# A change to a kernel

A Trainium2 kernel in Tile for eight cores. Each change is traced through the code before it is run; then its result is given, and at the end why.

## The inputs

From the reference program:

~~~python
kernel_name = 'mk_adj_preln_d1_adj_r2_a31870'
_drawn_inputs = setup_float32
def setup_float32(seed: int=0):
    np.random.seed(seed)
    _w = jnp.asarray
    def _rec_inputs():
        import jax
        import jax.numpy as jnp
        _gk = jax.random.key(0)
        x = -0.001547 + 1.001 * jax.random.normal(jax.random.fold_in(_gk, 1), (1354, 64), jnp.float32)
        _w = (1.0 + jnp.arange(1354, dtype=jnp.float32)) ** (-0.5)
        _w = _w / _w.mean()
        _pij = jnp.clip(0.0118168 * _w[:, None] * _w[None, :], 0.0, 1.0)
        _a = jax.random.uniform(jax.random.fold_in(_gk, 2), (1354, 1354)) < _pij
        _a = jnp.logical_or(_a, jnp.eye(1354, dtype=bool))
        _af = _a.astype(jnp.float32)
        _af = _af * jax.random.uniform(jax.random.fold_in(_gk, 3), (1354, 1354), jnp.float32, 0.05, 1)
        adj = _af
        return (x, adj)
    x, adj = _rec_inputs()
    def _L0_gnn_setup():
        import jax, jax.numpy as jnp
        import numpy as np
        def _laplacian(A):
            d = jnp.sum(A, axis=-1)
            dinv = 1.0 / jnp.sqrt(d)
            return A * dinv[:, None] * dinv[None, :]
        def _poly(A, theta):
            t = jax.nn.sigmoid(theta)
            N = A.shape[-1]
            P = jnp.eye(N, dtype=A.dtype)
            seg = P
            for i in range(theta.shape[0]):
                seg = seg @ A
                P = P + seg * t[i]
            return P
        key = jax.random.key(0)
        k1, k2, k3, k4 = jax.random.split(key, 4)
        N, DIN, DOUT, K_CHEB = (2048, 64, 64, 2)
        return {'x': jax.random.normal(k1, (N, DIN), dtype=jnp.float32), 'A': jax.random.uniform(k2, (N, N), dtype=jnp.float32), 'theta': jax.random.normal(k3, (K_CHEB,), dtype=jnp.float32), 'W': jax.random.normal(k4, (DOUT, DIN), dtype=jnp.float32) / np.float32(np.sqrt(DIN)), 'b': jnp.zeros((DOUT,), dtype=jnp.float32), 'k': 4}
    _L0_gnn_all = _L0_gnn_setup()
    _L0_gnn_in = {k: v for k, v in _L0_gnn_all.items() if k in ('theta', 'W', 'b')}
    del _L0_gnn_all
    return {'x': x, 'adj': adj, 'L0_gnn_theta': _L0_gnn_in['theta'], 'L0_gnn_W': _L0_gnn_in['W'], 'L0_gnn_b': _L0_gnn_in['b']}
def setup_float32(seed=0):
    import zlib
    import numpy as np
    out = dict(_drawn_inputs(seed))
    spreads = {'L0_gnn_b': (0.0, 0.1)}
    factors = {'L0_gnn_theta': 64.0}
    for name, (base, spread) in spreads.items():
        noise = np.random.default_rng([zlib.crc32(name.encode()), seed]).standard_normal(out[name].shape)
        drawn = base * np.exp(spread * noise) if base else spread * noise
        out[name] = jnp.asarray(drawn.astype(out[name].dtype))
    for name, factor in factors.items():
        out[name] = (out[name] * factor).astype(out[name].dtype)
    return out
def setup_inputs():
    return {k: jnp.asarray(v).astype(jnp.bfloat16) for k, v in setup_float32(0).items()}
~~~

## The kernel

This version passes the check below.

~~~python
import numpy as np
import ml_dtypes
import concourse.bass as bass
from concourse import mybir
F32 = mybir.dt.float32
BF = mybir.dt.bfloat16
AL = mybir.AluOpType
AF = mybir.ActivationFunctionType
AX = mybir.AxisListType
N = 1354
NT = 11
B2 = 1018
KP = [128] * 8 + [112] * 3
BC = [512, 512, 330]
SWD = [256, 256, 224]
def input_shard_spec():
    return {}
def kernel(tc, ins, outs):
    nc = tc.nc
    x, A, theta, W, b = (ins[k] for k in ("x", "adj", "L0_gnn_theta", "L0_gnn_W", "L0_gnn_b"))
    out = outs[0]
    bf = ml_dtypes.bfloat16
    ident_tab = nc.inline_tensor(np.eye(128, dtype=np.float32).astype(bf), name="ident_tab")
    e2 = np.zeros((42, 98 + 336), np.float32)
    for i in range(42):
        e2[i, 98 + 112 * (i // 14) + i % 14] = 1.0
    e2_tab = nc.inline_tensor(e2.astype(bf), name="e2_tab")
    with tc.sbuf_pool(name="sb", bufs=1) as sb, tc.psum_pool(name="ps", bufs=1) as ps, tc.manual_schedule():
        def T(shape, dt, name):
            return sb.tile(shape, dt, name=name)
        def bank(name, tag, dt=F32):
            return ps.tile([128, 512 if dt == F32 else 1024], dt, name=name, tag=tag)
        pid = nc.sync.partition_id()
        Ac1 = T([128, N], BF, "Ac1")
        T2f = T([128, N], BF, "T2f")
        At = [T([128, NT, BC[i]], BF, f"At{i}") for i in range(3)]
        IB = T([128, 128], BF, "IB")
        E2 = T([42, 336], BF, "E2")
        SW = T([106, 106], F32, "SW")
        th = T([128, 2], BF, "th")
        t = T([128, 2], F32, "t")
        bb = T([128, 64], BF, "bb")
        Wn = T([64, 64], BF, "Wn")
        xo = T([128, 2, 64], BF, "xo")
        zl = T([128, 128], BF, "zl")
        zr = T([128, 512], BF, "zr")
        KD = T([128, NT], F32, "KD")
        V2 = T([128, NT], BF, "V2")
        Q2 = T([128, 3, 2], BF, "Q2")
        QA = T([128, 2, 8], BF, "QA")
        I2 = T([128, 64], BF, "I2")
        qb2 = T([106, 736], F32, "qb2")
        g = T([128, NT, 64], BF, "g")
        YG1 = T([128, 8, 64], BF, "YG1")
        YG2 = T([112, 3, 64], BF, "YG2")
        own_d = T([128, 2], F32, "own_d")
        d1h = T([128, 2], F32, "d1h")
        eps = T([128, 1], F32, "eps")
        dum = T([128, 1], F32, "dum")
        jnk = T([128, N], BF, "jnk")
        jnk2 = T([42, N], BF, "jnk2")
        qb = T([128, N], F32, "qb")
        Z1 = T([128, N], F32, "Z1")
        Z2 = T([106, 736], F32, "Z2")
        def own1(src, c0, c1, i=None):
            i = pid if i is None else i
            return src[0:1024, c0:c1].rearrange("(p c) d -> p c d", c=8)[:, bass.ds(i, 1), :].rearrange(
                "p c d -> p (c d)")
        def own2(src, c0, c1, i=None):
            i = pid if i is None else i
            v = src[B2:N, c0:c1].rearrange("(t c p) d -> t c p d", t=3, c=8)
            return v[:, bass.ds(i, 1), :, :].rearrange("t c p d -> t (c p) d")
        def ktile(ap, s):
            if s < 8:
                return ap[:, 0:1024].rearrange("p (a c) -> p c a", c=8)[:, s, :]
            return ap[:, B2 + 112 * (s - 8):B2 + 112 * (s - 7)]
        hist = []
        def dma(depth, out_, in_, eng=None):
            i = (eng or nc.sync).dma_start(out=out_, in_=in_)
            if depth and len(hist) >= depth:
                tc.add_manual_dep(i.ins, hist[-depth].ins.name, mybir.DependencyInfo(
                    mybir.DependencyClass.Sync, mybir.DependencyReason.DATA), reason="pace loads")
            hist.append(i)
        def load(depth, s0, s1, i, eng=None):
            p = KP[s0]
            c0, c1 = 512 * i, 512 * i + BC[i]
            if s0 < 8:
                src = A[0:1024, c0:c1].rearrange("(a c) d -> a c d", c=8)[:, s0:s1, :]
            else:
                r = B2 + 112 * (s0 - 8)
                src = A[r:r + 112 * (s1 - s0), c0:c1].rearrange("(s a) d -> a s d", a=112)
            dma(depth, At[i][0:p, s0:s1, :], src, eng)
        nc.vector.memset(T2f[32:64, :], 0.0)
        nc.vector.memset(own_d[:], 1.0)
        nc.gpsimd.memset(zl[:], 0.0)
        nc.gpsimd.memset(zr[:], 0.0)
        nc.gpsimd.memset(KD[:, 8:NT], 1.0)
        nc.gpsimd.memset(eps[:], 1e-5)
        nc.gpsimd.memset(dum[:], 1.0)
        pidv = nc.vector.partition_id()
        pidg = nc.gpsimd.partition_id()
        nc.gpsimd.dma_start(out=xo[:, 0, :], in_=own1(x, 0, 64, pidg))
        nc.gpsimd.dma_start(out=xo[0:42, 1, :], in_=own2(x, 0, 64, pidg))
        nc.gpsimd.dma_start(out=Wn[:], in_=W[:, :])
        with tc.collective(replica_groups=[list(range(8))], sems=6,
                           shared_outs=[KD[:], V2[:], Q2[:], QA[:], g[:], YG1[:], YG2[:]]) as cc:
            sem = cc.sems
            def gather(i, o1, o2, K1, K2, K):
                i1 = cc.remote_dma_broadcast_einops(K1, o1, remote_sem=sem[i], repeat="R p f -> S p R f")
                i2 = cc.remote_dma_broadcast_einops(K2, o2, remote_sem=sem[i],
                                                    repeat="R (t p) f -> S (R p) t f", sizes={"p": 14})
                cc.wait_inc(sem[i], i1 + i2, acquire=[K[:]])
            dma(0, th[:], theta[:].unsqueeze(0).broadcast_to([128, 2]), nc.scalar)
            dma(0, IB[:], ident_tab[:, :], nc.scalar)
            load(0, 0, 1, 0, nc.scalar)
            dma(0, T2f[0:42, :], own2(A, 0, N))
            dma(0, Ac1[:, 0:1024], own1(A, 0, 1024))
            dma(0, Ac1[:, 1024:N], own1(A, 1024, N))
            load(0, 1, 2, 0)
            dma(0, T2f[64:106, 0:1020], own2(A, 4, 1024))
            for s in range(2, NT):
                load(6, s, s + 1, 0)
                if s == 6:
                    dma(6, T2f[64:106, B2:1242], own2(A, 1130, N))
            for s in range(NT):
                load(6, s, s + 1, 1)
            for s0, s1 in ((0, 2), (2, 4), (4, 6), (6, 8), (8, 10), (10, 11)):
                load(5, s0, s1, 2)
            U1 = [bank(f"U1_{i}", f"u1_{i}") for i in range(3)]
            U2 = [bank(f"U2_{i}", f"u2_{i}") for i in range(3)]
            for u, w in ((U1[0], 512), (U2[0], 256), (U1[1], 512), (U2[1], 256), (U2[2], 256), (U1[2], 512)):
                nc.tensor.matmul(u[:, 0:w], zl[:], zr[:, 0:w], start=True, stop=True, skip_group_check=True)
            def warm(n):
                for _ in range(n):
                    nc.tensor.matmul(U1[2][:], zl[:], zr[:], start=True, stop=True, skip_group_check=True)
            nc.scalar.activation(t[:], th[:], AF.Sigmoid)
            nc.scalar.sqrt(dum[:], dum[:])
            AT = T([128, NT, 170], BF, "AT")
            pA = bank("pA0", "A", BF)
            pB = bank("pB0", "B", BF)
            def rowsum(j, src, acc):
                nc.vector.tensor_scalar(out=j, in0=src, scalar1=1.0, scalar2=0.0, op0=AL.mult, op1=AL.add,
                                        accum_out=acc)
            stt = T([128, 2, 6], F32, "stt")
            mv = T([128, 2, 2], F32, "mv")
            rs = T([128, 2], F32, "rs")
            hh = T([128, 2, 64], BF, "hh")
            hT = T([64, 170], BF, "hT")
            WT = T([64, 64], BF, "WT")
            go = T([128, 2, 64], BF, "go")
            xb = T([128, 2, 64], F32, "xb")
            PO = [128, 42]
            rowsum(jnk2[:], T2f[0:42, :], own_d[0:42, 1:2])
            rowsum(jnk[:, 0:1024], Ac1[:, 0:1024], d1h[:, 0:1])
            rowsum(jnk[:, 1024:N], Ac1[:, 1024:N], d1h[:, 1:2])
            nc.vector.tensor_add(own_d[:, 0:1], d1h[:, 0:1], d1h[:, 1:2])
            gather(0, own_d[:, 0:1], own_d[0:42, 1:2], KD[:, 0:8].unsqueeze(2), KD[0:112, 8:NT].unsqueeze(2), KD)
            for s in range(NT):
                nc.tensor.transpose(pB[0:KP[s], s * 42:(s + 1) * 42], ktile(T2f[0:42, :], s), IB[0:42, 0:42])
            for s in range(8):
                nc.tensor.transpose(pA[:, s * 128:(s + 1) * 128], ktile(Ac1[:], s), IB[:])
            for s in range(8, NT):
                nc.tensor.transpose(pB[0:112, 462 + (s - 8) * 128:462 + (s - 7) * 128], ktile(Ac1[:], s), IB[:])
            def pre1(i):
                nc.scalar.activation(U1[i][:, 0:BC[i]], Ac1[:, 512 * i:512 * i + BC[i]], AF.Identity, scale=t[:, 0:1])
            def pre2(i):
                if i < 2:
                    nc.scalar.activation(
                        U2[i][0:106, 0:256].rearrange("p (a c) -> p a c", c=4),
                        T2f[0:106, 512 * i:512 * i + 512].rearrange("p (a c) -> p a c", c=8)[:, :, 0:4],
                        AF.Identity, scale=t[0:106, 0:1])
                else:
                    nc.scalar.activation(U2[i][0:106, 0:224], T2f[0:106, B2:1242], AF.Identity, scale=t[0:106, 0:1])
            pre1(0)
            nc.scalar.copy(AT[:, 0:4, 42:170], pA[:, 0:512].rearrange("p (s c) -> p s c", c=128))
            nc.scalar.copy(AT[:, 4:8, 42:170], pA[:, 512:1024].rearrange("p (s c) -> p s c", c=128))
            pre2(0)
            nc.vector.tensor_copy(AT[:, 0:8, 0:42], pB[:, 0:336].rearrange("p (s c) -> p s c", c=42))
            nc.vector.tensor_copy(AT[0:112, 8:NT, 0:42], pB[0:112, 336:462].rearrange("p (s c) -> p s c", c=42))
            nc.vector.tensor_copy(AT[0:112, 8:NT, 42:170], pB[0:112, 462:846].rearrange("p (s c) -> p s c", c=128))
            nc.gpsimd.memset(AT[0:6, 8, :], 0.0)
            def diag(i):
                lo, hi = 64 * i, 64 * i + 64
                v = U1[i][:].rearrange("p (a c) -> p a c", c=8)[lo:hi, :, bass.ds(pidv, 1)].rearrange(
                    "p a c -> p (a c)")
                nc.vector.scalar_tensor_tensor(out=v, in0=IB[lo:hi, lo:hi], scalar=own_d[lo:hi, 0:1], in1=v,
                                               op0=AL.mult, op1=AL.add)
            diag(0)
            nc.gpsimd.tensor_copy(I2[0:64, :], IB[0:64, 0:64])
            nc.gpsimd.tensor_copy(I2[64:128, :], IB[64:128, 64:128])
            nc.gpsimd.dma_start(out=E2[:], in_=e2_tab[:, bass.ds(98 - pidg * 14, 336)])
            nc.gpsimd.dma_start(out=bb[:], in_=b[:].unsqueeze(0).broadcast_to([128, 64]))
            nc.gpsimd.memset(Z2[:], 0.0)
            nc.gpsimd.memset(qb2[:], 0.0)
            nc.gpsimd.memset(SW[:], 0.0)
            nc.gpsimd.tensor_copy(SW[0:42, 64:106], IB[0:42, 0:42])
            nc.gpsimd.tensor_copy(SW[64:106, 0:42], IB[64:106, 64:106])
            DG2 = T([42, 2, 42], BF, "DG2")
            rdo = T([128, 2], F32, "rdo")
            sd = T([128, 2], F32, "sd")
            al = T([128, 2], F32, "al")
            ga = T([128, 2], F32, "ga")
            warm(4)
            def matvec(V, nm, tag):
                s_ = bank(nm, tag)
                for c, o in ((0, 42), (1, 0)):
                    for s in range(NT):
                        p = KP[s]
                        nc.tensor.matmul(s_[:, c:c + 1], AT[0:p, s, o:o + 128], V[0:p, s:s + 1],
                                         start=(s == 0), stop=(s == NT - 1))
                return s_
            L = T([128, NT, 170], BF, "L")
            rd = T([128, NT], F32, "rd")
            rdt = T([128, NT], F32, "rdt")
            V1 = T([128, NT], BF, "V1")
            def lscale(s, eng, two=False):
                p = KP[s]
                if two:
                    eng.tensor_scalar(out=L[0:p, s, :], in0=AT[0:p, s, :], scalar1=rd[0:p, s:s + 1],
                                      scalar2=t[0:p, 1:2], op0=AL.mult, op1=AL.mult)
                elif eng is nc.scalar:
                    nc.scalar.activation(L[0:p, s, :], AT[0:p, s, :], AF.Identity, scale=rdt[0:p, s:s + 1])
                else:
                    eng.tensor_scalar_mul(L[0:p, s, :], AT[0:p, s, :], rdt[0:p, s:s + 1])
            def main1(i, ks):
                for s in ks:
                    nc.tensor.matmul(U1[i][:, 0:BC[i]], L[0:KP[s], s, 42:170], At[i][0:KP[s], s, :],
                                     start=False, stop=(s == NT - 1), skip_group_check=True)
            def main2(i, ks):
                for s in ks:
                    p = KP[s]
                    kw = dict(start=False, stop=(s == NT - 1), skip_group_check=True)
                    if i < 2:
                        v = At[i][0:p, s, :].rearrange("p (a c) -> p a c", c=8)
                        nc.tensor.matmul(U2[i][0:42, 0:256], L[0:p, s, 0:42], v[:, :, 0:4], **kw)
                        nc.tensor.matmul(U2[i][64:106, 0:256], L[0:p, s, 0:42], v[:, :, 4:8], **kw)
                    else:
                        nc.tensor.matmul(U2[i][0:42, 6:168], L[0:p, s, 0:42], At[2][0:p, s, 0:162], **kw)
                        nc.tensor.matmul(U2[i][64:106, 56:224], L[0:p, s, 0:42], At[2][0:p, s, 162:330], **kw)
            nc.vector.reciprocal(rd[:], KD[:])
            lscale(0, nc.vector, True)
            lscale(1, nc.vector, True)
            nc.vector.tensor_scalar_mul(rdt[:], rd[:], t[:, 1:2])
            nc.scalar.sqrt(V1[:], rd[:])
            for s, e in ((2, 0), (3, 1), (4, 0), (5, 0), (6, 1), (7, 0), (8, 0), (9, 1), (10, 0)):
                lscale(s, nc.scalar if e else nc.vector)
            nc.vector.reciprocal(rdo[:], own_d[:])
            nc.scalar.sqrt(sd[:], own_d[:])
            pre1(1)
            pre2(1)
            main1(0, range(0, 4))
            mv1 = matvec(V1, "mv1", "A")
            main1(0, range(4, NT))
            Vo = T([128, 2], BF, "Vo")
            be = T([128, 2], F32, "be")
            nc.vector.tensor_mul(Vo[:], mv1[:, 0:2], rdo[:])
            gather(1, Vo[:, 0:1], Vo[0:42, 1:2], V2[:, 0:8].unsqueeze(2), V2[0:112, 8:NT].unsqueeze(2), V2)
            nc.vector.tensor_scalar_mul(al[:], sd[:], t[:, 1:2])
            nc.vector.tensor_scalar_mul(ga[:], sd[:], t[:, 0:1])
            nc.vector.tensor_mul(be[:], mv1[:, 0:2], ga[:])
            nc.vector.tensor_add(be[:], be[:], own_d[:])
            diag(1)
            pre1(2)
            pre2(2)
            for r in range(2):
                nc.vector.bn_stats(out=stt[0:PO[r], r, :], in_=xo[0:PO[r], r, :])
            for r in range(2):
                nc.vector.bn_aggr(out=mv[0:PO[r], r, :], in_=stt[0:PO[r], r, :])
            for r in range(2):
                nc.scalar.activation(rs[0:PO[r], r:r + 1], mv[0:PO[r], r, 1:2], AF.Sqrt, bias=eps[0:PO[r], :])
            for r in range(2):
                nc.vector.reciprocal(rs[0:PO[r], r:r + 1], rs[0:PO[r], r:r + 1])
            for r in range(2):
                p = PO[r]
                nc.vector.tensor_scalar(out=hh[0:p, r, :], in0=xo[0:p, r, :], scalar1=mv[0:p, r, 0:1],
                                        scalar2=rs[0:p, r:r + 1], op0=AL.subtract, op1=AL.mult)
            mv2 = matvec(V2, "mv2", "A")
            wv = T([128, 2], F32, "wv")
            qo = T([128, 2], F32, "qo")
            Qo = T([128, 2, 2], BF, "Qo")
            nc.vector.tensor_mul(wv[:], mv2[:, 0:2], al[:])
            nc.vector.tensor_add(wv[:], wv[:], be[:])
            nc.vector.reciprocal(wv[:], wv[:])
            nc.scalar.sqrt(Qo[:, :, 0], wv[:])
            nc.scalar.sqrt(qo[:], wv[:])
            nc.vector.tensor_sub(Qo[:, :, 1], qo[:], Qo[:, :, 0])
            inc = 0
            for i in range(2):
                for h in range(2):
                    inc += cc.remote_dma_broadcast_einops(
                        QA[64 * h:64 * h + 64, i, :].unsqueeze(2), Qo[64 * i:64 * i + 64, 0, h:h + 1],
                        remote_sem=sem[2], repeat="R p f -> S p R f")
            inc += cc.remote_dma_broadcast_einops(Q2[0:112, :, :], Qo[0:42, 1, :], remote_sem=sem[2],
                                                  repeat="R (t p) f -> S (R p) t f", sizes={"p": 14})
            cc.wait_inc(sem[2], inc, acquire=[QA[:], Q2[:]])
            main2(0, range(0, 5))
            pf = bank("pf", "B", BF)
            nc.tensor.transpose(pf[0:64, 0:64], Wn[:], IB[0:64, 0:64])
            nc.tensor.transpose(pf[0:64, 64:192], hh[:, 0, :], IB[:])
            nc.tensor.transpose(pf[0:64, 192:234], hh[0:42, 1, :], IB[0:42, 0:42])
            nc.scalar.copy(WT[:], pf[0:64, 0:64])
            nc.scalar.activation(hT[:], pf[0:64, 64:234], AF.Relu)
            main2(0, range(5, NT))
            pg = bank("pg", "B")
            nc.tensor.matmul(pg[:, 0:64], hT[:, 0:128], WT[:], start=True, stop=True)
            nc.tensor.matmul(pg[0:42, 64:128], hT[:, 128:170], WT[:], start=True, stop=True)
            nc.scalar.copy(go[:, 0, :], pg[:, 0:64])
            nc.scalar.copy(go[0:42, 1, :], pg[0:42, 64:128])
            gather(3, go[:, 0, :], go[0:42, 1, :], g[:, 0:8, :], g[0:112, 8:NT, :], g)
            nc.gpsimd.memset(g[0:6, 8, :], 0.0)
            nc.vector.tensor_scalar_mul(DG2[:, 0, :], IB[0:42, 0:42], own_d[0:42, 1:2])
            nc.vector.scalar_tensor_tensor(out=DG2[:, 1, :], in0=IB[0:42, 0:42], scalar=own_d[0:42, 1:2],
                                           in1=DG2[:, 0, :], op0=AL.mult, op1=AL.subtract)
            def expand(i, tag):
                pq = bank(f"pq{i}", tag)
                if i < 2:
                    v = pq[:].rearrange("p (a c) -> p c a", c=8)
                    for s in range(8):
                        nc.tensor.matmul(v[:, s, :], QA[:, i, s:s + 1].broadcast_to([128, 128]), I2[:],
                                         start=True, stop=True)
                else:
                    for s in range(8, NT):
                        a = 6 if s == 8 else 0
                        c = B2 + 112 * (s - 8) + a - 1024
                        for h in range(2):
                            nc.tensor.matmul(pq[:, c:c + 112 - a], Q2[0:112, s - 8, h:h + 1].broadcast_to([112, 128]),
                                             IB[0:112, a:112], start=(h == 0), stop=(h == 1))
                nc.scalar.copy(qb[:, 512 * i:512 * i + BC[i]], pq[:, 0:BC[i]])
                c0 = 256 * i
                if i < 2:
                    v = qb[:, 512 * i:512 * i + 512].rearrange("p (a c) -> p a c", c=8)
                    for lo, c in ((0, 0), (64, 4)):
                        nc.gpsimd.tensor_copy(qb2[lo:lo + 42, c0:c0 + 256].rearrange("p (a c) -> p a c", c=4),
                                              v[lo:lo + 42, :, c:c + 4])
                else:
                    nc.gpsimd.tensor_copy(qb2[0:42, c0 + 6:c0 + 168], qb[0:42, 1024:1186])
                    nc.gpsimd.tensor_copy(qb2[64:106, c0 + 56:c0 + 224], qb[64:106, 1186:N])
            m1 = T([128, 3, 8], F32, "m1")
            m2 = T([106, 3, 8], F32, "m2")
            c2 = T([106, 16], F32, "c2")
            f1 = T([128, 8], F32, "f1")
            f2 = T([106, 8], F32, "f2")
            def score1(i):
                c0, c1 = 512 * i, 512 * i + BC[i]
                nc.vector.tensor_mul(Z1[:, c0:c1], U1[i][:, 0:BC[i]], qb[:, c0:c1])
                nc.vector.max(out=m1[:, i, :], in_=Z1[:, c0:c1])
            def score2(i):
                c0, w = 256 * i, SWD[i]
                nc.vector.tensor_mul(Z2[:, c0:c0 + w], U2[i][0:106, 0:w], qb2[:, c0:c0 + w])
                nc.vector.max(out=m2[:, i, :], in_=Z2[:, c0:c0 + w])
            M1 = T([128, N], BF, "M1")
            M2 = T([106, 736], BF, "M2")
            MT1 = T([128, NT, 128], BF, "MT1")
            MT2 = T([128, 6, 106], BF, "MT2")
            def mask(Mt, Zt, f, c0, c1):
                nc.vector.scalar_tensor_tensor(out=Mt[:, c0:c1], in0=Zt[:, c0:c1], scalar=f[:, 3:4],
                                               in1=Zt[:, c0:c1], op0=AL.is_ge, op1=AL.mult)
            expand(0, "A")
            score1(0)
            score2(0)
            expand(1, "B")
            main2(1, range(0, NT))
            score2(1)
            nc.gpsimd.tensor_tensor(out=xb[:, 0, :], in0=xo[:, 0, :], in1=bb[:], op=AL.add)
            nc.gpsimd.tensor_tensor(out=xb[0:42, 1, :], in0=xo[0:42, 1, :], in1=bb[0:42], op=AL.add)
            main1(1, range(0, 4))
            expand(2, "A")
            for h in range(2):
                nc.tensor.matmul(U2[2][0:42, 6:168], DG2[:, h, :], E2[:, 6:168], start=False, stop=True,
                                 skip_group_check=True)
                nc.tensor.matmul(U2[2][64:106, 56:224], DG2[:, h, :], E2[:, 168:336], start=False, stop=True,
                                 skip_group_check=True)
            main2(2, range(NT))
            score2(2)
            nc.vector.max(out=c2[:, 0:8], in_=m2[:].rearrange("p a b -> p (a b)"))
            main1(1, range(4, 9))
            s_ = bank("sw", "u2_0")
            nc.tensor.matmul(s_[0:106, 0:8], SW[:], c2[:, 0:8], start=True, stop=True)
            main1(1, range(9, NT))
            nc.vector.tensor_copy(c2[:, 8:16], s_[0:106, 0:8])
            nc.vector.max(out=f2[:], in_=c2[:])
            mask(M2, Z2, f2, 0, 736)
            score1(1)
            def mtrans2():
                pm = bank("pm2", "u2_1", BF)
                mf = M2[:, 0:512].rearrange("p (a c) -> p c a", c=4)
                for k in range(4):
                    nc.tensor.transpose(pm[:, k * 128:k * 128 + 106], mf[:, k, :], IB[0:106, 0:106])
                for k in range(2):
                    nc.tensor.transpose(pm[0:112, (4 + k) * 128:(4 + k) * 128 + 106],
                                        M2[:, 512 + 112 * k:624 + 112 * k], IB[0:106, 0:106])
                pv = pm[:, 0:768].rearrange("p (s c) -> p s c", c=128)
                nc.scalar.copy(MT2[:, 0:4, :], pv[:, 0:4, 0:106])
                nc.scalar.copy(MT2[0:112, 4:6, :], pv[0:112, 4:6, 0:106])
            main1(2, range(0, 8))
            mtrans2()
            main1(2, range(8, NT))
            score1(2)
            nc.vector.max(out=f1[:], in_=m1[:].rearrange("p a b -> p (a b)"))
            def mask1(c):
                if c < 2:
                    z = Z1[:, 0:1024].rearrange("p (a c) -> p a c", c=8)[:, :, 4 * c:4 * c + 4]
                    m = M1[:, 0:1024].rearrange("p (a c) -> p a c", c=8)[:, :, 4 * c:4 * c + 4]
                else:
                    z, m = Z1[:, 1024:N], M1[:, 1024:N]
                nc.vector.scalar_tensor_tensor(out=m, in0=z, scalar=f1[:, 3:4], in1=z, op0=AL.is_ge, op1=AL.mult)
            def mtrans1(tag, ss, eng):
                pm = bank(f"pm1_{ss[0]}", tag, BF)
                for k, s in enumerate(ss):
                    nc.tensor.transpose(pm[0:KP[s], k * 128:(k + 1) * 128], ktile(M1[:], s), IB[:])
                p = KP[ss[0]]
                d, v = MT1[0:p, ss[0]:ss[-1] + 1, :], pm[0:p, 0:len(ss) * 128].rearrange("p (s c) -> p s c", c=128)
                if eng is nc.scalar:
                    nc.scalar.copy(d, v)
                else:
                    nc.vector.tensor_copy(d, v)
            y1 = bank("y1", "B")
            y2 = bank("y2", "u2_2")
            prods = [(k, o, k + (4 if o else 0)) for k in range(4) for o in (0, 64)]
            prods += [(4, 0, 8), (4, 64, 9), (5, 0, 9), (5, 64, 10)]
            for k, (c, o, s) in enumerate(prods):
                nc.tensor.matmul(y2[0:42, 0:64], MT2[0:KP[s], c, o:o + 42], g[0:KP[s], s, :], start=(k == 0),
                                 stop=(k == len(prods) - 1))
            yo1 = T([128, 64], BF, "yo1")
            yo2 = T([42, 64], BF, "yo2")
            def ymm1(ss):
                for s in ss:
                    nc.tensor.matmul(y1[:, 0:64], MT1[0:KP[s], s, :], g[0:KP[s], s, :], start=(s == 0),
                                     stop=(s == NT - 1))
            mask1(0)
            mtrans1("A", (0, 1, 2, 3), nc.scalar)
            nc.vector.scalar_tensor_tensor(out=yo2[:], in0=y2[0:42, 0:64], scalar=qo[0:42, 1:2], in1=xb[0:42, 1, :],
                                           op0=AL.mult, op1=AL.add)
            i2 = cc.remote_dma_broadcast_einops(YG2[:], yo2[:], remote_sem=sem[4],
                                                repeat="R (t p) f -> S (R p) t f", sizes={"p": 14})
            mask1(1)
            mtrans1("u2_0", (4, 5, 6, 7), nc.scalar)
            mask1(2)
            mtrans1("u1_2", (8, 9, 10), nc.vector)
            ymm1(range(8))
            ymm1((8, 9, 10))
            cc.wait_inc(sem[4], i2, acquire=[YG2[:]])
            nc.vector.scalar_tensor_tensor(out=yo1[:], in0=y1[:, 0:64], scalar=qo[:, 0:1], in1=xb[:, 0, :],
                                           op0=AL.mult, op1=AL.add)
            i1 = cc.remote_dma_broadcast_einops(YG1[:], yo1[:], remote_sem=sem[5], repeat="R p f -> S p R f")
            cc.wait_inc(sem[5], i1, acquire=[YG1[:]])
        nc.scalar.dma_start(out=out[1130:N, :].rearrange("(t p) d -> p t d", p=112), in_=YG2[:, 1:3, :])
        nc.scalar.dma_start(out=out[1024:1130, :], in_=YG2[6:112, 0, :])
        nc.sync.dma_start(out=out[0:1024, :].rearrange("(p c) d -> p c d", c=8), in_=YG1[:])
~~~

## The check

Each version is built for the chip and then run in the instruction-level simulator with its race detector on. The run must end, and the outputs must be finite and agree with the reference within bounds. A version can fail by a data race, a semaphore race, a deadlock, NaN or inf, wrong values, a read of memory that it has not written, or a refusal by the build. The simulator fills memory that was never written with NaN and refuses most reads of bytes that still belong to an earlier tile. Tile gives a tile its slot at its first write; tiles of one tag take their slots in the order in which the code first writes them, while other ready work may be reordered; a deadlock over slots is found when the kernel is built.

## Change 1, to the kernel above

~~~diff
--- before.py
+++ after.py
@@ -35,7 +35,7 @@
         T2f = T([128, N], BF, "T2f")
         At = [T([128, NT, BC[i]], BF, f"At{i}") for i in range(3)]
         IB = T([128, 128], BF, "IB")
-        E2 = T([42, 336], BF, "E2")
+        E2 = T([106, 224], BF, "E2")
         SW = T([106, 106], F32, "SW")
         th = T([128, 2], BF, "th")
         t = T([128, 2], F32, "t")
@@ -54,8 +54,9 @@
         YG1 = T([128, 8, 64], BF, "YG1")
         YG2 = T([112, 3, 64], BF, "YG2")
         own_d = T([128, 2], F32, "own_d")
-        d1h = T([128, 2], F32, "d1h")
+        d1h = T([128, 3], F32, "d1h")
         eps = T([128, 1], F32, "eps")
+        d2s = T([106, 1], F32, "d2s")
         dum = T([128, 1], F32, "dum")
         jnk = T([128, N], BF, "jnk")
         jnk2 = T([42, N], BF, "jnk2")
@@ -91,17 +92,25 @@
                 src = A[r:r + 112 * (s1 - s0), c0:c1].rearrange("(s a) d -> a s d", a=112)
             dma(depth, At[i][0:p, s0:s1, :], src, eng)
         nc.vector.memset(T2f[32:64, :], 0.0)
+        nc.vector.memset(d2s[:], 0.0)
         nc.vector.memset(own_d[:], 1.0)
         nc.gpsimd.memset(zl[:], 0.0)
         nc.gpsimd.memset(zr[:], 0.0)
         nc.gpsimd.memset(KD[:, 8:NT], 1.0)
         nc.gpsimd.memset(eps[:], 1e-5)
         nc.gpsimd.memset(dum[:], 1.0)
+        nc.vector.memset(Z2[:], 0.0)
+        nc.vector.memset(qb2[:], 0.0)
+        nc.vector.memset(SW[:], 0.0)
+        nc.vector.memset(E2[:], 0.0)
         pidv = nc.vector.partition_id()
         pidg = nc.gpsimd.partition_id()
         nc.gpsimd.dma_start(out=xo[:, 0, :], in_=own1(x, 0, 64, pidg))
         nc.gpsimd.dma_start(out=xo[0:42, 1, :], in_=own2(x, 0, 64, pidg))
         nc.gpsimd.dma_start(out=Wn[:], in_=W[:, :])
+        for o, a, c in ((0, 0, 0), (64, 168, 56)):
+            nc.gpsimd.dma_start(out=E2[o:o + 42, c:c + 168], in_=e2_tab[:, bass.ds(98 + a - pidg * 14, 168)])
+        nc.gpsimd.dma_start(out=bb[:], in_=b[:].unsqueeze(0).broadcast_to([128, 64]))
         with tc.collective(replica_groups=[list(range(8))], sems=6,
                            shared_outs=[KD[:], V2[:], Q2[:], QA[:], g[:], YG1[:], YG2[:]]) as cc:
             sem = cc.sems
@@ -151,10 +160,17 @@
             xb = T([128, 2, 64], F32, "xb")
             PO = [128, 42]
             rowsum(jnk2[:], T2f[0:42, :], own_d[0:42, 1:2])
-            rowsum(jnk[:, 0:1024], Ac1[:, 0:1024], d1h[:, 0:1])
+            rowsum(jnk[:, 0:512], Ac1[:, 0:512], d1h[:, 0:1])
+            nc.scalar.activation(jnk[:, 512:1024], Ac1[:, 512:1024], AF.Identity, accum_out=d1h[:, 2:3])
             rowsum(jnk[:, 1024:N], Ac1[:, 1024:N], d1h[:, 1:2])
-            nc.vector.tensor_add(own_d[:, 0:1], d1h[:, 0:1], d1h[:, 1:2])
+            nc.vector.scalar_tensor_tensor(out=own_d[:, 0:1], in0=d1h[:, 0:1], scalar=d1h[:, 1:2], in1=d1h[:, 2:3],
+                                           op0=AL.add, op1=AL.add)
+            nc.gpsimd.tensor_copy(SW[0:42, 64:106], IB[0:42, 0:42])
+            nc.gpsimd.tensor_copy(SW[64:106, 0:42], IB[64:106, 64:106])
+            nc.gpsimd.tensor_copy(I2[0:64, :], IB[0:64, 0:64])
+            nc.gpsimd.tensor_copy(I2[64:128, :], IB[64:128, 64:128])
             gather(0, own_d[:, 0:1], own_d[0:42, 1:2], KD[:, 0:8].unsqueeze(2), KD[0:112, 8:NT].unsqueeze(2), KD)
+            nc.gpsimd.dma_start(out=d2s[64:106, :], in_=own_d[0:42, 1:2])
             for s in range(NT):
                 nc.tensor.transpose(pB[0:KP[s], s * 42:(s + 1) * 42], ktile(T2f[0:42, :], s), IB[0:42, 0:42])
             for s in range(8):
@@ -178,7 +194,7 @@
             nc.vector.tensor_copy(AT[:, 0:8, 0:42], pB[:, 0:336].rearrange("p (s c) -> p s c", c=42))
             nc.vector.tensor_copy(AT[0:112, 8:NT, 0:42], pB[0:112, 336:462].rearrange("p (s c) -> p s c", c=42))
             nc.vector.tensor_copy(AT[0:112, 8:NT, 42:170], pB[0:112, 462:846].rearrange("p (s c) -> p s c", c=128))
-            nc.gpsimd.memset(AT[0:6, 8, :], 0.0)
+            nc.vector.memset(AT[0:6, 8, :], 0.0)
             def diag(i):
                 lo, hi = 64 * i, 64 * i + 64
                 v = U1[i][:].rearrange("p (a c) -> p a c", c=8)[lo:hi, :, bass.ds(pidv, 1)].rearrange(
@@ -186,16 +202,6 @@
                 nc.vector.scalar_tensor_tensor(out=v, in0=IB[lo:hi, lo:hi], scalar=own_d[lo:hi, 0:1], in1=v,
                                                op0=AL.mult, op1=AL.add)
             diag(0)
-            nc.gpsimd.tensor_copy(I2[0:64, :], IB[0:64, 0:64])
-            nc.gpsimd.tensor_copy(I2[64:128, :], IB[64:128, 64:128])
-            nc.gpsimd.dma_start(out=E2[:], in_=e2_tab[:, bass.ds(98 - pidg * 14, 336)])
-            nc.gpsimd.dma_start(out=bb[:], in_=b[:].unsqueeze(0).broadcast_to([128, 64]))
-            nc.gpsimd.memset(Z2[:], 0.0)
-            nc.gpsimd.memset(qb2[:], 0.0)
-            nc.gpsimd.memset(SW[:], 0.0)
-            nc.gpsimd.tensor_copy(SW[0:42, 64:106], IB[0:42, 0:42])
-            nc.gpsimd.tensor_copy(SW[64:106, 0:42], IB[64:106, 64:106])
-            DG2 = T([42, 2, 42], BF, "DG2")
             rdo = T([128, 2], F32, "rdo")
             sd = T([128, 2], F32, "sd")
             al = T([128, 2], F32, "al")
@@ -242,38 +248,23 @@
             lscale(1, nc.vector, True)
             nc.vector.tensor_scalar_mul(rdt[:], rd[:], t[:, 1:2])
             nc.scalar.sqrt(V1[:], rd[:])
-            for s, e in ((2, 0), (3, 1), (4, 0), (5, 0), (6, 1), (7, 0), (8, 0), (9, 1), (10, 0)):
+            mv1 = matvec(V1, "mv1", "A")
+            nc.vector.reciprocal(rdo[:], own_d[:])
+            for s, e in ((2, 0), (3, 1), (4, 0), (5, 0)):
                 lscale(s, nc.scalar if e else nc.vector)
-            nc.vector.reciprocal(rdo[:], own_d[:])
-            nc.scalar.sqrt(sd[:], own_d[:])
-            pre1(1)
-            pre2(1)
-            main1(0, range(0, 4))
-            mv1 = matvec(V1, "mv1", "A")
-            main1(0, range(4, NT))
+            main1(0, range(0, 6))
             Vo = T([128, 2], BF, "Vo")
             be = T([128, 2], F32, "be")
             nc.vector.tensor_mul(Vo[:], mv1[:, 0:2], rdo[:])
             gather(1, Vo[:, 0:1], Vo[0:42, 1:2], V2[:, 0:8].unsqueeze(2), V2[0:112, 8:NT].unsqueeze(2), V2)
+            for s, e in ((6, 1), (7, 0), (8, 0), (9, 1), (10, 0)):
+                lscale(s, nc.scalar if e else nc.vector)
+            nc.scalar.sqrt(sd[:], own_d[:])
             nc.vector.tensor_scalar_mul(al[:], sd[:], t[:, 1:2])
             nc.vector.tensor_scalar_mul(ga[:], sd[:], t[:, 0:1])
             nc.vector.tensor_mul(be[:], mv1[:, 0:2], ga[:])
             nc.vector.tensor_add(be[:], be[:], own_d[:])
-            diag(1)
-            pre1(2)
-            pre2(2)
-            for r in range(2):
-                nc.vector.bn_stats(out=stt[0:PO[r], r, :], in_=xo[0:PO[r], r, :])
-            for r in range(2):
-                nc.vector.bn_aggr(out=mv[0:PO[r], r, :], in_=stt[0:PO[r], r, :])
-            for r in range(2):
-                nc.scalar.activation(rs[0:PO[r], r:r + 1], mv[0:PO[r], r, 1:2], AF.Sqrt, bias=eps[0:PO[r], :])
-            for r in range(2):
-                nc.vector.reciprocal(rs[0:PO[r], r:r + 1], rs[0:PO[r], r:r + 1])
-            for r in range(2):
-                p = PO[r]
-                nc.vector.tensor_scalar(out=hh[0:p, r, :], in0=xo[0:p, r, :], scalar1=mv[0:p, r, 0:1],
-                                        scalar2=rs[0:p, r:r + 1], op0=AL.subtract, op1=AL.mult)
+            nc.vector.tensor_copy(d2s[0:42, :], own_d[0:42, 1:2])
             mv2 = matvec(V2, "mv2", "A")
             wv = T([128, 2], F32, "wv")
             qo = T([128, 2], F32, "qo")
@@ -293,24 +284,27 @@
             inc += cc.remote_dma_broadcast_einops(Q2[0:112, :, :], Qo[0:42, 1, :], remote_sem=sem[2],
                                                   repeat="R (t p) f -> S (R p) t f", sizes={"p": 14})
             cc.wait_inc(sem[2], inc, acquire=[QA[:], Q2[:]])
-            main2(0, range(0, 5))
-            pf = bank("pf", "B", BF)
-            nc.tensor.transpose(pf[0:64, 0:64], Wn[:], IB[0:64, 0:64])
-            nc.tensor.transpose(pf[0:64, 64:192], hh[:, 0, :], IB[:])
-            nc.tensor.transpose(pf[0:64, 192:234], hh[0:42, 1, :], IB[0:42, 0:42])
-            nc.scalar.copy(WT[:], pf[0:64, 0:64])
-            nc.scalar.activation(hT[:], pf[0:64, 64:234], AF.Relu)
-            main2(0, range(5, NT))
-            pg = bank("pg", "B")
-            nc.tensor.matmul(pg[:, 0:64], hT[:, 0:128], WT[:], start=True, stop=True)
-            nc.tensor.matmul(pg[0:42, 64:128], hT[:, 128:170], WT[:], start=True, stop=True)
-            nc.scalar.copy(go[:, 0, :], pg[:, 0:64])
-            nc.scalar.copy(go[0:42, 1, :], pg[0:42, 64:128])
-            gather(3, go[:, 0, :], go[0:42, 1, :], g[:, 0:8, :], g[0:112, 8:NT, :], g)
-            nc.gpsimd.memset(g[0:6, 8, :], 0.0)
-            nc.vector.tensor_scalar_mul(DG2[:, 0, :], IB[0:42, 0:42], own_d[0:42, 1:2])
-            nc.vector.scalar_tensor_tensor(out=DG2[:, 1, :], in0=IB[0:42, 0:42], scalar=own_d[0:42, 1:2],
-                                           in1=DG2[:, 0, :], op0=AL.mult, op1=AL.subtract)
+            pre1(1)
+            diag(1)
+            pre2(1)
+            pre2(2)
+            nc.vector.scalar_tensor_tensor(out=U2[2][0:106, 0:224], in0=E2[:], scalar=d2s[:], in1=U2[2][0:106, 0:224],
+                                           op0=AL.mult, op1=AL.add)
+            pre1(2)
+            main1(0, range(6, NT))
+            main2(0, range(0, NT))
+            for r in range(2):
+                nc.vector.bn_stats(out=stt[0:PO[r], r, :], in_=xo[0:PO[r], r, :])
+            for r in range(2):
+                nc.vector.bn_aggr(out=mv[0:PO[r], r, :], in_=stt[0:PO[r], r, :])
+            for r in range(2):
+                nc.scalar.activation(rs[0:PO[r], r:r + 1], mv[0:PO[r], r, 1:2], AF.Sqrt, bias=eps[0:PO[r], :])
+            for r in range(2):
+                nc.vector.reciprocal(rs[0:PO[r], r:r + 1], rs[0:PO[r], r:r + 1])
+            for r in range(2):
+                p = PO[r]
+                nc.vector.tensor_scalar(out=hh[0:p, r, :], in0=xo[0:p, r, :], scalar1=mv[0:p, r, 0:1],
+                                        scalar2=rs[0:p, r:r + 1], op0=AL.subtract, op1=AL.mult)
             def expand(i, tag):
                 pq = bank(f"pq{i}", tag)
                 if i < 2:
@@ -340,14 +334,16 @@
             c2 = T([106, 16], F32, "c2")
             f1 = T([128, 8], F32, "f1")
             f2 = T([106, 8], F32, "f2")
-            def score1(i):
+            def zmul1(i):
                 c0, c1 = 512 * i, 512 * i + BC[i]
                 nc.vector.tensor_mul(Z1[:, c0:c1], U1[i][:, 0:BC[i]], qb[:, c0:c1])
-                nc.vector.max(out=m1[:, i, :], in_=Z1[:, c0:c1])
-            def score2(i):
+            def zmax1(i):
+                nc.vector.max(out=m1[:, i, :], in_=Z1[:, 512 * i:512 * i + BC[i]])
+            def zmul2(i):
                 c0, w = 256 * i, SWD[i]
                 nc.vector.tensor_mul(Z2[:, c0:c0 + w], U2[i][0:106, 0:w], qb2[:, c0:c0 + w])
-                nc.vector.max(out=m2[:, i, :], in_=Z2[:, c0:c0 + w])
+            def zmax2(i):
+                nc.vector.max(out=m2[:, i, :], in_=Z2[:, 256 * i:256 * i + SWD[i]])
             M1 = T([128, N], BF, "M1")
             M2 = T([106, 736], BF, "M2")
             MT1 = T([128, NT, 128], BF, "MT1")
@@ -356,22 +352,21 @@
                 nc.vector.scalar_tensor_tensor(out=Mt[:, c0:c1], in0=Zt[:, c0:c1], scalar=f[:, 3:4],
                                                in1=Zt[:, c0:c1], op0=AL.is_ge, op1=AL.mult)
             expand(0, "A")
-            score1(0)
-            score2(0)
             expand(1, "B")
+            zmul1(0)
+            zmul2(0)
+            zmax1(0)
+            zmax2(0)
             main2(1, range(0, NT))
-            score2(1)
+            zmul2(1)
+            zmax2(1)
             nc.gpsimd.tensor_tensor(out=xb[:, 0, :], in0=xo[:, 0, :], in1=bb[:], op=AL.add)
             nc.gpsimd.tensor_tensor(out=xb[0:42, 1, :], in0=xo[0:42, 1, :], in1=bb[0:42], op=AL.add)
             main1(1, range(0, 4))
             expand(2, "A")
-            for h in range(2):
-                nc.tensor.matmul(U2[2][0:42, 6:168], DG2[:, h, :], E2[:, 6:168], start=False, stop=True,
-                                 skip_group_check=True)
-                nc.tensor.matmul(U2[2][64:106, 56:224], DG2[:, h, :], E2[:, 168:336], start=False, stop=True,
-                                 skip_group_check=True)
             main2(2, range(NT))
-            score2(2)
+            zmul2(2)
+            zmax2(2)
             nc.vector.max(out=c2[:, 0:8], in_=m2[:].rearrange("p a b -> p (a b)"))
             main1(1, range(4, 9))
             s_ = bank("sw", "u2_0")
@@ -379,8 +374,9 @@
             main1(1, range(9, NT))
             nc.vector.tensor_copy(c2[:, 8:16], s_[0:106, 0:8])
             nc.vector.max(out=f2[:], in_=c2[:])
+            zmul1(1)
             mask(M2, Z2, f2, 0, 736)
-            score1(1)
+            zmax1(1)
             def mtrans2():
                 pm = bank("pm2", "u2_1", BF)
                 mf = M2[:, 0:512].rearrange("p (a c) -> p c a", c=4)
@@ -392,10 +388,23 @@
                 pv = pm[:, 0:768].rearrange("p (s c) -> p s c", c=128)
                 nc.scalar.copy(MT2[:, 0:4, :], pv[:, 0:4, 0:106])
                 nc.scalar.copy(MT2[0:112, 4:6, :], pv[0:112, 4:6, 0:106])
-            main1(2, range(0, 8))
+            main1(2, range(0, NT))
+            pf = bank("pf", "u1_1", BF)
+            nc.tensor.transpose(pf[0:64, 0:64], Wn[:], IB[0:64, 0:64])
+            nc.tensor.transpose(pf[0:64, 64:192], hh[:, 0, :], IB[:])
+            nc.tensor.transpose(pf[0:64, 192:234], hh[0:42, 1, :], IB[0:42, 0:42])
+            nc.scalar.copy(WT[:], pf[0:64, 0:64])
+            nc.scalar.activation(hT[:], pf[0:64, 64:234], AF.Relu)
+            pg = bank("pg", "u1_1")
+            nc.tensor.matmul(pg[:, 0:64], hT[:, 0:128], WT[:], start=True, stop=True)
+            nc.tensor.matmul(pg[0:42, 64:128], hT[:, 128:170], WT[:], start=True, stop=True)
+            nc.scalar.copy(go[:, 0, :], pg[:, 0:64])
+            nc.scalar.copy(go[0:42, 1, :], pg[0:42, 64:128])
+            gather(3, go[:, 0, :], go[0:42, 1, :], g[:, 0:8, :], g[0:112, 8:NT, :], g)
+            nc.gpsimd.memset(g[0:6, 8, :], 0.0)
             mtrans2()
-            main1(2, range(8, NT))
-            score1(2)
+            zmul1(2)
+            zmax1(2)
             nc.vector.max(out=f1[:], in_=m1[:].rearrange("p a b -> p (a b)"))
             def mask1(c):
                 if c < 2:
@@ -418,9 +427,6 @@
             y2 = bank("y2", "u2_2")
             prods = [(k, o, k + (4 if o else 0)) for k in range(4) for o in (0, 64)]
             prods += [(4, 0, 8), (4, 64, 9), (5, 0, 9), (5, 64, 10)]
-            for k, (c, o, s) in enumerate(prods):
-                nc.tensor.matmul(y2[0:42, 0:64], MT2[0:KP[s], c, o:o + 42], g[0:KP[s], s, :], start=(k == 0),
-                                 stop=(k == len(prods) - 1))
             yo1 = T([128, 64], BF, "yo1")
             yo2 = T([42, 64], BF, "yo2")
             def ymm1(ss):
@@ -429,14 +435,17 @@
                                      stop=(s == NT - 1))
             mask1(0)
             mtrans1("A", (0, 1, 2, 3), nc.scalar)
+            mask1(1)
+            mtrans1("u2_0", (4, 5, 6, 7), nc.scalar)
+            mask1(2)
+            mtrans1("u1_0", (8, 9, 10), nc.vector)
+            for k, (c, o, s) in enumerate(prods):
+                nc.tensor.matmul(y2[0:42, 0:64], MT2[0:KP[s], c, o:o + 42], g[0:KP[s], s, :], start=(k == 0),
+                                 stop=(k == len(prods) - 1))
             nc.vector.scalar_tensor_tensor(out=yo2[:], in0=y2[0:42, 0:64], scalar=qo[0:42, 1:2], in1=xb[0:42, 1, :],
                                            op0=AL.mult, op1=AL.add)
             i2 = cc.remote_dma_broadcast_einops(YG2[:], yo2[:], remote_sem=sem[4],
                                                 repeat="R (t p) f -> S (R p) t f", sizes={"p": 14})
-            mask1(1)
-            mtrans1("u2_0", (4, 5, 6, 7), nc.scalar)
-            mask1(2)
-            mtrans1("u1_2", (8, 9, 10), nc.vector)
             ymm1(range(8))
             ymm1((8, 9, 10))
             cc.wait_inc(sem[4], i2, acquire=[YG2[:]])
~~~

### Trace

1. The diff in order.
 - `E2` becomes `[106, 224]`. `d1h` gains a third column. `d2s [106, 1]` F32 is new.
 - Vector memsets are added for `d2s`, `Z2`, `qb2`, `SW` and `E2`. Two Pool DMAs fill `E2`, and the `bb` DMA moves up.
 - The row sum of `Ac1` is split: columns 0:512 on Vector, 512:1024 on Scalar, 1024:N on Vector. One `scalar_tensor_tensor` adds the three parts.
 - The `SW` and `I2` copies move before gather 0. A Pool DMA copies `own_d[0:42, 1:2]` to `d2s[64:106, :]`. The memset of `AT[0:6, 8, :]` moves to Vector.
 - `DG2` goes. `mv1` moves ahead of `main1(0, ...)`, and the `lscale` calls split into 2..5 and 6..10.
 - `pre1(1)`, `diag(1)`, `pre2(1)`, `pre2(2)`, `pre1(2)` and the layer norm move after gather 2. A Vector add into `U2[2]` replaces the `DG2` matmuls.
 - `score1` and `score2` split into multiply and max. `pf`, `pg` and gather 3 move late, to tag `u1_1`.
 - `pm1_8` moves from `u1_2` to `u1_0`. The `y2` products and the `yo2` send move after all `mtrans1` calls.

2. `E2` indices. The table has width 98 + 336 = 434. The slice starts at `98 + a - pidg * 14`: a=0 gives 98 for core 0 and 0 for core 7; a=168 gives 266 and 168. The largest end is 266 + 168 = 434, in bounds. Destinations are rows 0:42, columns 0:168, and rows 64:106, columns 56:224. The old matmuls put `E2[:, 6:168]` at columns 6:168 and `E2[:, 168:336]` at 56:224. The placement is the same except for columns 0:6 of the upper rows.

3. Do those extra columns hurt? On core 0, rows i=0..5 have ones at column i, so `U2[2][i, i]` gains a degree. `zmul2(2)` multiplies by `qb2[:, 512:736]`. `expand(2)` writes rows 0:42 only from `c0 + 6`, so columns 512:518 keep the memset zero. A finite value times 0 is 0. Closed by `nc.gpsimd.tensor_copy(qb2[0:42, c0 + 6:c0 + 168], ...)`.

4. Who writes every byte the new add reads? `E2[0:106]` is cleared whole, so rows 42:64 and the uncovered columns are 0. `d2s` is cleared whole, rows 64:106 come by DMA from `own_d`, and rows 0:42 from `nc.vector.tensor_copy(d2s[0:42, :], own_d[0:42, 1:2])`. Both sources follow the row sum that writes `own_d[0:42, 1:2]`. The DMA has F32 on both sides, and Tile's dependency tracking orders it after the memset and before the add. `U2[2][0:106, 0:224]` is written by the zero matmul and then by `pre2(2)`. Nothing is left unwritten.

5. Is the add legal, and does its value survive? It has one PSUM tensor input (`in1`), one SBUF tensor and an SBUF pointer scalar, all starting at partition 0, with F32 output to PSUM. The Trainium skill's PSUM page allows at most one PSUM tensor input and 4-byte writes; both hold. It also says Vector writes do not change the written bits, and that a matmul without `first_mm` adds where the bit is set. The zero matmul on `U2[2][:, 0:256]` set those bits on all quadrants. No start=True matmul touches that bank again before `main2(2)`, so `main2(2)` adds onto `t0*A + d*I`. The old hi/lo bf16 pair gave the same diagonal up to rounding.

6. Is the seeded data of the other banks safe after the moves? `warm(4)` writes `U1[2]` with start=True and stands before `pre1(2)`. `pre1(1)` precedes `diag(1)`, which precedes `main1(1, range(0, 4))`. `pre2(1)` precedes `main2(1, ...)`. A start=True matmul after a seed was the risk; none exists.

7. `T2f[64:106]` columns 1018:1020 are written by two DMAs, the second from A columns 1130 on. `pre2(1)` reads up to column 512+63*8+3 = 1019, so it meets the overlap. In both versions the second DMA is traced before `pre2(1)`, so the same bytes are read on either side of the change. The passing result therefore carries over here.

8. Degree. The Scalar part reads `Ac1[:, 512:1024]`, writes `jnk[:, 512:1024]` and accumulates into F32 `d1h[:, 2:3]`. The parts 512 + 512 + 330 sum to 1354 = N. `own_d[:, 0:1] = (d1h0 + d1h1) + d1h2`. The skill's ScalarE page gives ACTIVATE an fp32 accumulator output. Only summation order changes.

9. `AT` and `L`. The Vector memset of `AT[0:6, 8, :]` follows the copies into those rows on the same queue, and Tile tracks it before `matvec`. `main1(0, range(0, 6))` reads `L` 0..5: 0 and 1 are scaled early, 2..5 just above. `main1(0, range(6, NT))` and `main2(0, range(0, NT))` come after 6..10. All eleven exist in time.

10. Could in-order engines lock? PE runs mv1, which needs `AT` and `V1` but no scaled `L` tile. Vector passes `lscale` 2, 4, 5 before `Vo`, which waits for mv1; PE's next matmuls then have `L`. mv2 waits for gather 1, sent after `Vo`. `wv` waits for mv2, and gather 2 follows. Then Scalar `pre1(1)` feeds Vector `diag(1)`, and Scalar's `pre2(2)` feeds the add. None needs later PE work. No cycle.

11. PSUM tags.
 - A: pA0, mv1, mv2, pq0, pq2, pm1_0. `be`, the last reader of mv1, is before mv2; `wv` reads mv2 before pq0.
 - B: pB0, pq1, y1. Readers are the `AT` copies, then the `qb` copy.
 - u1_0: U1_0 last read by `zmul1(0)`, then pm1_8.
 - u1_1: U1_1, pf, pg. `zmul1(1)` is traced before `pf`, and WT and hT read pf before pg is written.
 - u1_2: U1_2 alone.
 - u2_0: U2_0, sw, pm1_4. u2_1: U2_1, pm2. u2_2: U2_2, y2.
 Would PE hold Vector up at `pf`? PE waits for `zmul1(1)`, which needs `main1(1, ...)` and `qb`, both earlier on their queues. Closed.

12. Gather 3 late. `go` comes from pg; hh, Wn and xo are ready long before. Sends keep the order sem 0, 1, 2, 3, 4, 5, each semaphore used once with unchanged counts. The memset of `g[0:6, 8, :]` still follows the wait that acquires `g`. `y2` and `ymm1` are traced after that. Which engine performs the wait is not printed, but nothing issued after gather 3 is needed to reach its sends. The `yo2` send still precedes `wait_inc(sem[4], ...)`.

13. Moved setup. `SW` and `qb2` are cleared on Vector before the Pool copies that fill them; `Z2` is cleared before its products. `bb` is loaded before `xb`. `I2` and `SW` read only `IB`. No name is read before its writer. SBUF shrinks with `DG2` and the narrower `E2`.

14. Split scoring. `zmax1(1)` follows `zmul1(1)` with `mask(M2, ...)` between; these touch Z1/m1 and M2/Z2/f2. `f1` follows `zmax1(2)`, with m1 full in all three slots. `c2` follows m2 slots 0, 1, 2. The values are unchanged.

15. Forecast: no fault was met. The riskiest new access is the Vector add into `U2[2]` in place of the matmuls; it is closed by the zero matmul that set the bank's bits and by `main2(2, range(NT))` running with start=False. Correct results are expected, with a small remainder for builder details of the Scalar accumulator output.

Verdict before the run: it passes the check (chance of passing: 88 in 100).

### Result

The version passed the check.

## Why change 1 passed

A near version read memory that it had not written, or went out of bounds:

~~~text
concourse.bass_interp.WorkerFailure: Worker process crashed during simulation: 1 (exit code 1), 2 (exit code 1), 3 (exit code 1), 4 (exit code 1), 5 (exit code 1), 6 (exit code 1), 7 (exit code 1), 8 (exit code 1)
Worker 1 raised RuntimeError: Attempt to read data for sbuf tensor IB_109 (id: 11) accessed memory that's uninitialized
(The other workers' errors are in this exception's `raised`, and on stderr.)
~~~

From that version to this one:

~~~diff
--- before.py
+++ after.py
@@ -112,8 +112,4 @@
             nc.gpsimd.dma_start(out=E2[o:o + 42, c:c + 168], in_=e2_tab[:, bass.ds(98 + a - pidg * 14, 168)])
         nc.gpsimd.dma_start(out=bb[:], in_=b[:].unsqueeze(0).broadcast_to([128, 64]))
-        nc.gpsimd.tensor_copy(SW[0:42, 64:106], IB[0:42, 0:42])
-        nc.gpsimd.tensor_copy(SW[64:106, 0:42], IB[64:106, 64:106])
-        nc.gpsimd.tensor_copy(I2[0:64, :], IB[0:64, 0:64])
-        nc.gpsimd.tensor_copy(I2[64:128, :], IB[64:128, 64:128])
         with tc.collective(replica_groups=[list(range(8))], sems=6,
                            shared_outs=[KD[:], V2[:], Q2[:], QA[:], g[:], YG1[:], YG2[:]]) as cc:
@@ -170,4 +166,8 @@
             nc.vector.scalar_tensor_tensor(out=own_d[:, 0:1], in0=d1h[:, 0:1], scalar=d1h[:, 1:2], in1=d1h[:, 2:3],
                                            op0=AL.add, op1=AL.add)
+            nc.gpsimd.tensor_copy(SW[0:42, 64:106], IB[0:42, 0:42])
+            nc.gpsimd.tensor_copy(SW[64:106, 0:42], IB[64:106, 64:106])
+            nc.gpsimd.tensor_copy(I2[0:64, :], IB[0:64, 0:64])
+            nc.gpsimd.tensor_copy(I2[64:128, :], IB[64:128, 64:128])
             gather(0, own_d[:, 0:1], own_d[0:42, 1:2], KD[:, 0:8].unsqueeze(2), KD[0:112, 8:NT].unsqueeze(2), KD)
             nc.gpsimd.dma_start(out=d2s[64:106, :], in_=own_d[0:42, 1:2])
@@ -250,8 +250,8 @@
             nc.scalar.sqrt(V1[:], rd[:])
             mv1 = matvec(V1, "mv1", "A")
-            main1(0, range(0, 6))
             nc.vector.reciprocal(rdo[:], own_d[:])
             for s, e in ((2, 0), (3, 1), (4, 0), (5, 0)):
                 lscale(s, nc.scalar if e else nc.vector)
+            main1(0, range(0, 6))
             Vo = T([128, 2], BF, "Vo")
             be = T([128, 2], F32, "be")
~~~

The place that broke in the near version is the setup copying out of `IB`. There, four Pool copies, such as `nc.gpsimd.tensor_copy(SW[0:42, 64:106], IB[0:42, 0:42])`, stood before `with tc.collective(...)`. The only writer of `IB`, `dma(0, IB[:], ident_tab[:, :], nc.scalar)`, is issued inside that block, later in the code. Tile orders a read after a write only when the write is traced first; here no write had been traced, so the copies had nothing to wait for. The message names the buffer: `sbuf tensor IB_109 ... uninitialized`. Which copy read first is not printed; likely the first.

In this version the four copies stand after the `scalar_tensor_tensor` that forms `own_d[:, 0:1]`, so the load of `IB` precedes them and they wait for it. The Vector memset of `SW` precedes them too.

The hunks also put `main1(0, range(0, 6))` after the `lscale` calls for 2 to 5. With it ahead, as in the near version, the matmuls for tiles 2 to 5 would have read `L` before its writer was traced. The near run stopped at `IB`, so that second fault has no run of its own (not run). The deciding rule, a writer traced before its reader, comes from the code and the message.

On a chip. No chip run of this version is shown, and a pass in the simulator leaves that open.

The trace in hindsight. The forecast was right. Step 13 decided the `IB` risk, though briefly: "`I2` and `SW` read only `IB`", without quoting its load. Step 9 closed the `L` order. Step 7 holds: for i=1 the slice is `512:1024`, the last column read is 512 + 63*8 + 3 = 1019, and `pre2(1)` is traced after both DMAs before the change and after it, so the same bytes are read. Step 12 rested on unprinted wait machinery; by default `wait_inc` holds no engine. The pass settles the accumulator doubt of step 15 for the simulator.

To carry over. When setup copies are moved earlier, or matmuls are moved past the scaling that feeds them, find the first writer of each source in code order and check that it is still traced before the read.
